# A change to a kernel

A Trainium2 kernel in raw Bass. Each change is traced through the code before it is run; then its result is given, and at the end why.

## The inputs

From the reference program:

~~~python
kernel_name = 'mk_adaln_d1_jaxref_r4_f00bca'
_drawn_inputs = setup_inputs
def setup_inputs(seed: int=0):
    np.random.seed(seed)
    _w = jnp.asarray
    def _L0_attn_setup():
        import jax, jax.numpy as jnp
        import numpy as np
        EPS = 1e-08
        def _combine(c1, c2):
            a1, b1 = c1
            a2, b2 = c2
            return (a1 * a2, a2 * b1 + b2)
        key = jax.random.key(seed)
        ks = jax.random.split(key, 5)
        B, S, D = (4, 512, 256)
        H = 2 * D
        x = jax.random.normal(ks[0], (B, S, D), dtype=jnp.float32)
        rms_scale = jnp.ones((D,), dtype=jnp.float32)
        split_scale = jax.random.uniform(ks[1], (D,), dtype=jnp.float32)
        W_K = jax.random.normal(ks[2], (D, H), dtype=jnp.float32) * D ** (-0.5)
        W_ugg = jax.random.normal(ks[3], (D, 3 * H), dtype=jnp.float32) * D ** (-0.5)
        W_out = jax.random.normal(ks[4], (H, D), dtype=jnp.float32) * H ** (-0.5)
        return {'x': x, 'rms_scale': rms_scale, 'split_scale': split_scale, 'W_K': W_K, 'W_ugg': W_ugg, 'W_out': W_out}
    _L0_attn_in = _L0_attn_setup()
    def _L0_ffn_setup():
        import jax, jax.numpy as jnp
        import numpy as np
        N_EMBED = 256
        FFN_HIDDEN = 1024
        NUM_EXPERTS = 8
        TOP_K = 2
        key = jax.random.key(seed)
        ks = jax.random.split(key, 8)
        d, f, E = (N_EMBED, FFN_HIDDEN, NUM_EXPERTS)
        s_d = 1.0 / np.sqrt(d)
        s_f = 1.0 / np.sqrt(f)
        return {'x': jax.random.normal(ks[0], (2, 512, d), dtype=jnp.float32), 'Wg': jax.random.uniform(ks[1], (d, E), jnp.float32, -s_d, s_d), 'bg': jax.random.uniform(ks[2], (E,), jnp.float32, -s_d, s_d), 'W1': jax.random.uniform(ks[3], (E, d, f), jnp.float32, -s_d, s_d), 'b1': jax.random.uniform(ks[4], (E, f), jnp.float32, -s_d, s_d), 'W2': jax.random.uniform(ks[5], (E, f, d), jnp.float32, -s_f, s_f), 'b2': jax.random.uniform(ks[6], (E, d), jnp.float32, -s_f, s_f)}
    _L0_ffn_in = _L0_ffn_setup()
    _L0_c = _w((lambda *s: np.random.randn(*s).astype(np.float32) * 0.05)(4, 256))
    _L0_wmod = _w((lambda *s: np.random.randn(*s).astype(np.float32) * 0.05)(256, 6 * 256) * 256 ** (-0.5))
    _d = {'L0_attn_x': _L0_attn_in['x'], 'L0_attn_rms_scale': _L0_attn_in['rms_scale'], 'L0_attn_split_scale': _L0_attn_in['split_scale'], 'L0_attn_W_K': _L0_attn_in['W_K'], 'L0_attn_W_ugg': _L0_attn_in['W_ugg'], 'L0_attn_W_out': _L0_attn_in['W_out'], 'L0_ffn_Wg': _L0_ffn_in['Wg'], 'L0_ffn_bg': _L0_ffn_in['bg'], 'L0_ffn_W1': _L0_ffn_in['W1'], 'L0_ffn_b1': _L0_ffn_in['b1'], 'L0_ffn_W2': _L0_ffn_in['W2'], 'L0_ffn_b2': _L0_ffn_in['b2'], 'L0_c': _L0_c, 'L0_wmod': _L0_wmod}
    _x0 = _d['L0_attn_x']
    _d['L0_attn_x'] = jax.random.normal(jax.random.fold_in(jax.random.key(seed), 1), (4, 1024, 256), dtype=_x0.dtype)
    del _x0
    return _d
def setup_inputs(seed=0):
    import zlib
    import numpy as np
    out = dict(_drawn_inputs(seed))
    spreads = {'L0_attn_rms_scale': (1.0, 0.6)}
    factors = {'L0_attn_split_scale': 4.433,
     'L0_attn_W_K': 8.0,
     'L0_ffn_bg': 8.0,
     'L0_ffn_b1': 25.42,
     'L0_ffn_b2': 8.0}
    for name, (base, spread) in spreads.items():
        noise = np.random.default_rng([zlib.crc32(name.encode()), seed]).standard_normal(out[name].shape)
        drawn = base * np.exp(spread * noise) if base else spread * noise
        out[name] = jnp.asarray(drawn.astype(out[name].dtype))
    for name, factor in factors.items():
        out[name] = (out[name] * factor).astype(out[name].dtype)
    return out
~~~

## The kernel

This version passes the check below. Parts that the changes do not touch are left out, as marked.

~~~python
from contextlib import ExitStack
import concourse.bass as bass
from concourse import mybir
F32 = mybir.dt.float32
F32R = mybir.dt.float32r
BF16 = mybir.dt.bfloat16
I32 = mybir.dt.int32
ALU = mybir.AluOpType
ACT = mybir.ActivationFunctionType
AX = mybir.AxisListType.X
D = 256
H = 512
E = 8
FF = 1024
NF = FF // 128
T = 512
TE = 256
MW = 8
DW = D + MW
NG = 8
NB = 4
TOK = NG * T
CAP = TOK
MAGIC = 0x5F3759DF
KINDS = (("in_gated", 2), ("u_gated", 1), ("k_ready", 0), ("out_gated", 3))
X_LOADED = ("x_loaded0", "x_loaded1", "x_loaded2")
SEMAPHORES = (
    "x_loaded0", "x_loaded1", "x_loaded2", "wk_loaded", "wugg_loaded", "wout_loaded", "wmod_loaded", "wmod2_loaded",
    "vec_loaded", "gate_loaded", "b2_loaded", "const_made", "iota_made", "vec_turned", "vec_copied", "c_sigmoid",
    "c_silu", "scale_made", "mod_made", "mod0_copied", "mod_copied", "mod_guarded", "mod_written", "mod_loaded0",
    "mod_loaded1", "mod_loaded2", "zero_made", "pads_zeroed", "w_high", "w_low", "wout_high", "wout_low", "b1_copied",
    "x_stats", "x_scaled", "h_ready", "h_squared", "rms_ready", "xn_ready", "xn_turned", "xn_high", "xn_low",
    "h_gated", "main_done", "in_gated", "k_ready", "out_gated", "u_gated", "w_ready", "scanned",
    "o_gated", "o_high", "o_low", "o_low_last", "projected", "y_added", "x2_ready", "x2_stored0", "x2_stored1",
    "x2_stats", "x2_scaled", "x2_scaled_last", "h2_ready", "h2_ready_last", "h2_turned", "h2t_copied", "logits_done",
    "chosen", "ranked", "ranks_read", "places_ready", "sent0", "sent1", "sent2", "counted", "late_ready",
# ... lines 37 to 44 stand in the diff
    out_rows = out.rearrange("b s d -> (b s) d")
    Xd = nc.dram_tensor("disp_x", (E * CAP + E * 256, DW), F32, kind="Internal").ap()
    Xm = Xd.rearrange("r (q c) -> (r q) c", c=MW)
    modd = nc.dram_tensor("mod_rows", (NB, 6 * D), F32, kind="Internal").ap()
    def rows(t, g):
        return t[g * T:(g + 1) * T, :].rearrange("(j p) d -> p j d", p=128)
    with ExitStack() as ctx:
        def sb(stack, name, shape, dt=F32):
            return stack.enter_context(nc.sbuf_tensor(name, shape, dt))
        h2all = sb(ctx, "h2all", [128, 4 * NG, DW])
        wraw0 = sb(ctx, "wraw", [128, 4096])
        mb = sb(ctx, "mb", [128, 3, 6 * D])
        x2b = sb(ctx, "x2b", [128, 2, 4, D])
        ident = sb(ctx, "ident", [128, 128])
        upper = sb(ctx, "upper", [128, 128], BF16)
        ones = sb(ctx, "ones", [128, 128], BF16)
        zcol = sb(ctx, "zcol", [128, 1])
        vrow = sb(ctx, "vrow", [76, 128])
        vT = sb(ctx, "vT", [128, 76])
        sv = sb(ctx, "sv", [128, 2])
        sgc = sb(ctx, "sgc", [128, 8])
        scT = sb(ctx, "scT", [128, 2, NB])
        wg = sb(ctx, "wg", [128, 2, E])
        bgb = sb(ctx, "bgb", [128, E])
        ioi = sb(ctx, "ioi", [128, 210], I32)
# ... lines 70 to 85 left out
        pos = sb(ctx, "pos", [128, 2, 4 * NG], I32)
# ... lines 87 to 91 left out
        prei = sb(ctx, "prei", [128, 2, E], I32)
        nf = sb(ctx, "nf", [128, 2, E])
        few = sb(ctx, "few", [128, 1], I32)
        gl = sb(ctx, "gl", [128, 1])
        lateint = sb(ctx, "lateint", [1, 1], I32)
        ncmp = sb(ctx, "ncmp", [128, 2, E, 14])
        kf2 = sb(ctx, "kf2", [128, 2, E])
        kpk = sb(ctx, "kpk", [128, 2], I32)
        kf = sb(ctx, "kf", [128, E])
        nmint = sb(ctx, "nmint", [128, E], I32)
        tp = [ctx.enter_context(nc.psum_tensor(f"tp{i}", [128, 512], F32)) for i in range(2)]
        mm = [ctx.enter_context(nc.psum_tensor(f"mm{i}", [128, 512], F32)) for i in range(4)]
        yb = [ctx.enter_context(nc.psum_tensor(f"yb{i}", [128, 512], F32)) for i in range(2)]
# ... lines 105 to 119 left out
            cy = sb(p1, "cy", [128, 4])
            og = sb(p1, "og", [128, 2, T])
            oh = sb(p1, "oh", [128, 3, T], F32R)
            ol = sb(p1, "ol", [128, 3, T], F32R)
            h2T = sb(p1, "h2T", [128, 2, T])
        with ExitStack() as p2:
            SH = [None, None]
            SL = [None, None]
            for i in range(2):
                SH[i] = sb(p2, f"SH{i}", [128, 4096], F32R)
                SL[i] = sb(p2, f"SL{i}", [128, 4096], F32R)
            xin = sb(p2, "xin", [128, 2, DW])
            xm = sb(p2, "xm", [128, 2, MW])
            tokb = sb(p2, "tokb", [128, 2], I32)
            wsl = sb(p2, "wsl", [128, 3, 2, 2])
            wB = sb(p2, "wB", [128, 2])
            nom = sb(p2, "nom", [128, 2])
            gbr = sb(p2, "gbr", [128, 2, D])
            fh = sb(p2, "fh", [128, 2, TE], F32R)
            fl = sb(p2, "fl", [128, 2, TE], F32R)
            h32 = sb(p2, "h32", [128, 2, TE])
# ... lines 141 to 146 stand in the diff
        modr = x2f[0:NB, 0:6 * D]
        mtmp = x2f[0:NB, 6 * D:8 * D].rearrange("p (a d) -> p a d", a=2)
        h2f = h2all[:, :, :].rearrange("p a d -> p (a d)")
        wmod_sb = h2f[:, 0:12 * D].rearrange("p (c n) -> p c n", c=2)
        wo_raw = h2f[:, 12 * D:16 * D].rearrange("p (c n) -> p c n", c=4)
        zfill = h2all[:, 31, :]
        wraw = [wraw0[:, :], h2f[:, 0:4096]]
        wat = wraw[0].rearrange("p (c n) -> p c n", c=2)
        em8 = iof[:, 0:32].rearrange("p (j e) -> p j e", j=4)
        ebase = iof[:, 32:64].rearrange("p (j e) -> p j e", j=4)
        thr = iof[:, 64:176].rearrange("p (e m) -> p e m", e=E)
        tq = iof[:, 176:178]
        nom0 = iof[:, 178:180]
        p32 = iof[:, 196:204].rearrange("p (h i) -> p h i", h=2)
        dump = iof[:, 180:196].rearrange("p (j e) -> p j e", j=2)
        S = {name: ctx.enter_context(nc.semaphore("s_" + name)) for name in SEMAPHORES}
        own = {"dve_a": 0, "dve_b": 0, "dve_c": 0, "act_own": 0, "pool_own": 0}
        def past(e, name, n):
            if n > 0:
                e.wait_ge(S[name], n)
        def bc(ap, j):
            return ap.unsqueeze(1).to_broadcast([128, j, ap.shape[-1]])
# ... lines 169 to 184 left out
        def mod(b, n):
            return mb[:, b % 3, n * D:(n + 1) * D]
# ... lines 187 to 230 left out
        def counter(e, engine, names):
            rl = {k: e.alloc_register(f"{engine}_{k}") for k in names}
            for r in rl.values():
                e.reg_mov(r, 0)
            def due(name, by):
                e.reg_add(rl[name], rl[name], by)
                e.wait_ge(S[name], rl[name])
                if engine in ("pool", "sp"):
                    e.sem_inc(S["tick_" + engine], 1)
            return rl, due
        def pads_put(e, n):
            for j in range(2):
                e.indirect_dma_start(out=Xm, out_offset=bass.IndirectOffsetOnAxis(ap=prei[:, j, n:n + 1], axis=0),
                                     in_=prem[:, j, :], in_offset=None).then_inc(S["pads_sent1" if n else "pads_sent0"], 16)
        def sp_program(e):
# ... lines 246 to 258 left out
            e.dma_start(wmod_sb[:, :, 0:512], wmod[:, 0:512].rearrange("(c p) n -> p c n", p=128))\
                .then_inc(S["wmod_loaded"], 16)
            e.dma_start(wat[:, :, 0:H], W_K.rearrange("(c p) n -> p c n", p=128)).then_inc(S["wk_loaded"], 16)
            e.dma_start(wmod_sb[:, :, 512:1536], wmod[:, 512:1536].rearrange("(c p) n -> p c n", p=128))\
                .then_inc(S["wmod2_loaded"], 16)
            e.dma_start(wat[:, :, H:4 * H], W_ugg.rearrange("(c p) n -> p c n", p=128)).then_inc(S["wugg_loaded"], 16)
            e.dma_start(wo_raw, W_out.rearrange("(c p) n -> p c n", p=128)).then_inc(S["wout_loaded"], 16)
            e.dma_start(wg[:, :, :], Wg.rearrange("(c p) n -> p c n", p=128)).then_inc(S["gate_loaded"], 16)
            e.dma_start(bgb[:, :], bg.partition_broadcast(128)).then_inc(S["gate_loaded"], 16)
            e.dma_start(xb[:, 1, :, :], rows(x_rows, 1)).then_inc(S["x_loaded1"], 16)
            e.dma_start(xb[:, 2, :, :], rows(x_rows, 2)).then_inc(S["x_loaded2"], 16)
            e.wait_ge(S["mod_guarded"], 1)
            e.dma_start(modd, modr).then_inc(S["mod_written"], 16)
            e.wait_ge(S["mod_written"], 16)
            e.dma_start(mb[:, 0, 2 * D:6 * D], modd[0, 2 * D:6 * D].partition_broadcast(128))\
                .then_inc(S["mod_loaded0"], 16)
            for b in range(1, 3):
                e.dma_start(mb[:, b, :], modd[b, :].partition_broadcast(128)).then_inc(S[f"mod_loaded{b}"], 16)
            e.wait_ge(S["zero_made"], 1)
            for n in range(E):
                e.dma_start(Xd[n * CAP:n * CAP + 128, :], zfill).then_inc(S["pads_zeroed"], 16)
            e.wait_ge(S["w_low"], 4)
# ... lines 281 to 293 stand in the diff
            e.wait_ge(S["x2_scaled"], NG - 1)
            e.wait_ge(S["x2_scaled_last"], 1)
            e.wait_ge(S["x2_stored0"], 16 * (NG // 2))
            e.wait_ge(S["x2_stored1"], 16 * (NG // 2))
            e.dma_start(b2b[:, :, :].rearrange("p e d -> p (e d)"),
                        b2.rearrange("e d -> (e d)").partition_broadcast(128)).then_inc(S["b2_loaded"], 16)
            r_pos, r_at, r_last = (e.alloc_register("sp_" + k) for k in ("pos", "at", "last"))
            rl, due = counter(e, "sp", ("rows_turned", "meta_copied"))
            def load(rows_of):
                due("rows_turned", 2)
                due("meta_copied", 1)
                for j in range(2):
                    e.dma_start(xin[:, j, :], rows_of(j)).then_inc(S["rows_loaded"], 16)
            r_late = e.alloc_register("sp_late")
            e.wait_ge(S["late_ready"], 1)
            e.reg_load(r_late, lateint[0:1, 0:1])
            e.reg_mov(r_last, CAP - 128)
            e.wait_ge(S["sent0"], 16 * 8 * 4)
            e.wait_ge(S["sent1"], 16 * 8 * 2)
            e.wait_ge(S["pads_sent0"], 32)
            with e.If_ne(r_late, 0):
                e.wait_ge(S["sent2"], 16 * 8 * 2)
                e.wait_ge(S["counts_ready"], 1)
                e.reg_load(r_last, nmint[0:1, 0:1])
            e.sem_inc(S["rows_turned"], 2)
            e.sem_inc(S["meta_copied"], 1)
            for n in range(E):
# ... lines 321 to 324 left out
                e.reg_mov(r_pos, 0)
                def rows_of(j):
                    e.reg_alu(r_at, r_pos, r_last, ALU.min)
                    e.reg_add(r_at, r_at, n * CAP)
                    e.reg_add(r_pos, r_pos, 128)
                    return Xd[bass.ds(e.snap(r_at, min_val=0, max_val=E * CAP - 128), 128), :]
                def tile(first, parts):
                    load(rows_of)
                    if first and n == 0:
                        e.wait_ge(S["counts_ready"], 2)
                        e.reg_load(r_last, nmint[0:1, n:n + 1])
                    if first and n + 2 < E:
# ... lines 337 to 348 left out
        def pool_program(e):
# ... lines 350 to 375 left out
            e.iota(prem[:, :, 4].bitcast(I32), [[128, 2]], base=0, channel_multiplier=1).then_inc(S["meta_made"], 1)
            e.iota(prem[:, :, 5].bitcast(I32), [[0, 2]], base=5, channel_multiplier=0).then_inc(S["meta_made"], 1)
            e.wait_ge(S["vec_copied"], 1)
            e.tensor_tensor(sv[:, :], vT[:, 64:66], vT[:, 66:68], ALU.mult).then_inc(S["scale_made"], 1)
            e.wait_ge(S["c_sigmoid"], 1)
            e.tensor_tensor(scT[:, :, :].rearrange("p c b -> p b c"), vT[:, 68:76].rearrange("p (b c) -> p b c", b=NB),
                            sgc[:, :].rearrange("p (b c) -> p b c", b=NB), ALU.mult).then_inc(S["c_silu"], 1)
            e.wait_ge(S["iota_made"], 6 + E // 2)
            e.tensor_copy(iof[:, 0:196], ioi[:, 0:196]).then_inc(S["iota_made"], 1)
            def token_columns():
# ... lines 386 to 389 left out
                e.iota(h2all[:, :, D + 4].bitcast(I32), [[128, 4 * NG]], base=0, channel_multiplier=1)\
                    .then_inc(S["meta_made"], 1)
                e.iota(h2all[:, :, D + 5].rearrange("p (b t) -> p b t", b=NB).bitcast(I32), [[6, NB], [0, 8]], base=5,
                       channel_multiplier=0).then_inc(S["meta_made"], 1)
            def ln1_modulate(g):
# ... lines 395 to 401 left out
                link(e, e.tensor_tensor(hg, hg, bc(mod(b, 1), 4), ALU.mult), "pool_own")
                e.tensor_tensor(hg, hg, bc(mod(b, 0), 4), ALU.add).then_inc(S["h_ready"], 1)
# ... lines 404 to 407 left out
            def gate_y(g):
# ... lines 409 to 411 left out
                e.tensor_tensor(x2b[:, g % 2, :, :], x2b[:, g % 2, :, :], bc(mod(b, 2), 4), ALU.mult)\
                    .then_inc(S["h_gated"], 1)
            def ln2_modulate(g):
# ... lines 415 to 417 left out
                link(e, e.tensor_tensor(hv, hv, bc(mod(b, 4), 4), ALU.mult), "pool_own")
                e.tensor_tensor(hv, hv, bc(mod(b, 3), 4), ALU.add).then_inc(S["h2_ready"], 1)
            def send(g, half):
# ... lines 421 to 425 left out
                for j in range(4 * g + 2 * half, 4 * g + 2 * half + 2):
                    for p in (pos[:, 0, :], pos[:, 1, :]):
                        e.indirect_dma_start(out=Xd, out_offset=bass.IndirectOffsetOnAxis(ap=p[:, j:j + 1], axis=0),
                                             in_=h2all[:, j, :], in_offset=None).then_inc(S[name], 16)
# ... lines 430 to 440 left out
                low_of_o(4 * g)
                if 2 <= g < NG - 1:
                    ln2_modulate(g - 2)
                if g == 3:
                    e.wait_ge(S["pad_places"], 1)
                    e.wait_ge(S["pads_zeroed"], 16 * E)
                    pads_put(e, 0)
                if g >= 1:
                    gate_y(g - 1)
                low_of_o(4 * g + 1)
                if g >= 3:
                    send(g - 3, 0)
                low_of_o(4 * g + 2)
            g = NG - 1
            send(g - 3, 1)
            ln2_modulate(g - 1)
            send(g - 2, 0)
            send(g - 2, 1)
            for q in range(5, 8):
                split_low(e, 0, q)
            send(g - 1, 0)
# ... lines 462 to 468 stand in the diff
                due("meta_copied", 1)
                for j in range(2):
                    e.indirect_dma_start(out=gbr[:, j, :], out_offset=None, in_=modd.rearrange("b (n d) -> (b n) d", d=D),
                                         in_offset=bass.IndirectOffsetOnAxis(ap=xm[:, j, 5:6].bitcast(I32), axis=0))\
# ... lines 473 to 481 stand in the diff
            gather()
            e.wait_ge(S["pad_places"], 2)
            e.wait_ge(S["few_ready"], 1)
            r_few = e.alloc_register("pool_few")
            e.reg_load(r_few, few[0:1, 0:1])
            with e.If_ne(r_few, 0):
                for n in range(1, E):
                    pads_put(e, n)
                e.wait_ge(S["pads_sent1"], 32 * (E - 1))
            e.sem_inc(S["pads_done"], 1)
            for n in range(E):
                def tile(first, parts):
                    if first and n + 1 < E:
# ... lines 495 to 509 stand in the diff
                e.wait_ge(S[("wk_loaded", "wugg_loaded")[part]], 16)
                e.wait_ge(S["scale_made"], 1)
                e.activation(WH[:, k, cols], wat[:, k, cols], ACT.Copy, scale=sv[:, k:k + 1]).then_inc(S["w_high"], 1)
            def mod_rows(n):
                e.wait_ge(S["mod_made"], n + 3)
                e.activation(modr[:, n * 512:(n + 1) * 512], mm[n][0:NB, :], ACT.Copy).then_inc(S["mod_copied"], 1)
            def ln1_scale(g):
                e.wait_ge(S["x_stats"], g + 1)
                past(e, "y_added", g - 2)
                for j in range(4):
                    i = e.activation(hb[:, g % 3, j, :], xb[:, g % 3, j, :], ACT.Identity,
                                     scale=rsn[:, g % 2, 0, j:j + 1], bias=rsn[:, g % 2, 1, j:j + 1])
                i.then_inc(S["x_scaled"], 1)
            def ln1_square(g):
                e.wait_ge(S["h_ready"], g + 1)
                past(e, "xn_turned", 2 * g)
                past(e, "rms_ready", g - 1)
                for j in range(4):
                    i = e.activation(xnb[:, j, :], hb[:, g % 3, j, :], ACT.Square, accum_out=ss[:, g % 2, j:j + 1])
                i.then_inc(S["h_squared"], 1)
            def ln1_xn(g):
# ... lines 531 to 539 left out
            def gates(g, hc):
# ... lines 541 to 546 left out
                link(e, e.activation(kb[:, hc, 0:1], kb[:, hc, T:T + 1] if g % 2 else zcol[:, :], ACT.Copy), "act_own")
# ... lines 548 to 636 left out
            rl, due = counter(e, "act", ("layer1_done", "hidden_low", "layer2_done", "rows_turned"))
            def part():
                for k in range(2):
                    due("rows_turned", 1)
                    e.activation(fh[:, k, :], tp[k][:, 0:TE], ACT.Copy).then_inc(S["rows_high"], 1)
            e.reg_mov(rl["rows_turned"], 2)
            e.sem_inc(S["gelu_done"], 4)
# ... lines 644 to 648 left out
            for n in range(E):
                def tile(first, parts):
                    c_ = slice(0, 128 * parts)
                    for f in range(NF):
                        due("layer1_done", 1)
                        due("hidden_low", 1)
                        due("layer2_done", 1)
                        bias = b1T[:, n * NF + f:n * NF + f + 1]
                        e.activation(h32[:, f % 2, c_], mm[f % 4][:, c_], ACT.Gelu_apprx_tanh, bias=bias)
                        e.activation(hh[:, f, c_], mm[f % 4][:, c_], ACT.Gelu_apprx_tanh, bias=bias)\
                            .then_inc(S["gelu_done"], 1)
                        if first and n + 1 < E and f >= 4:
# ... lines 661 to 663 left out
        def pe_program(e):
# ... lines 665 to 692 left out
            def project(g, hc):
# ... lines 694 to 700 left out
                for j in range(4):
                    o = yb[j // 2][:, (j % 2) * D:(j % 2 + 1) * D]
# ... lines 703 to 707 left out
            def turn_h2(g):
                e.wait_ge(S["h2_ready"], min(g + 1, NG - 1))
# ... lines 710 to 729 left out
            def rank(g):
# ... lines 731 to 742 left out
                e.matmul(o, ones[:, :], bc(csum[:, :], 4), start=False, stop=True,
# ... lines 744 to 749 left out
            for to, c0 in ((mm[3], D), (yb[0], 0)):
# ... lines 751 to 775 left out
                    rank(g - 3)
                if last:
                    turn_h2(g - 2)
                main(g, 2)
                project(g, 0)
                if last:
                    logits(g - 2)
                main_part(g, 3, 0)
                if not last:
                    turn_xn(g + 1)
                main_part(g, 3, 1)
                project(g, 1)
            g = NG - 1
            rank(g - 2)
            project(g, 2)
            project(g, 3)
            turn_h2(g - 1)
            logits(g - 1)
            turn_h2(g)
            rank(g - 1)
            logits(g)
# ... lines 797 to 803 stand in the diff
                    for j in range(2):
                        i = e.transpose(tp[k][:, j * 128:(j + 1) * 128], xin[:, j, k * 128:(k + 1) * 128], ident[:, :])
                    i.then_inc(S["rows_turned"], 1)
            e.reg_mov(rl["hidden_low"], 2)
            e.sem_inc(S["layer2_done"], NF)
            turn()
            ks = []
            for n in range(E):
                s = n % 2
                w1h, w1l = (t[s][:, 0:2048].rearrange("p (c n) -> p c n", c=2) for t in (SH, SL))
                w2h, w2l = (t[s][:, 2048:4096].rearrange("p (c n) -> p c n", c=NF) for t in (SH, SL))
                split_done(e, n)
                def layer1(f, parts):
                    due("gelu_done", 1)
                    for k in range(2):
                        for t, (a, b) in enumerate(((w1h, fh), (w1h, fl), (w1l, fh))):
                            i = e.matmul(mm[f % 4][:, 0:TE], a[:, k, f * 128:(f + 1) * 128], b[:, k, :],
                                         start=(k == 0 and t == 0), stop=(k == 1 and t == 2))
# ... lines 822 to 828 stand in the diff
                            i = e.matmul(yb[0][:, j * D:(j + 1) * D], a[:, f, j * 128:(j + 1) * 128], b[:, f, :],
                                         start=(f == 0 and j == 0 and t == 0), stop=(f == NF - 1 and t == 2),
                                         skip_group_check=True)
                    i.then_inc(S["layer2_done"], 1)
                def tile(first, parts):
                    due("rows_low", 2)
                    for f in range(NF):
                        layer1(f, parts)
                        if f >= 4:
                            layer2(f - 4, parts)
                    layer2(NF - 4, parts)
                    if first and n == 0:
                        e.wait_ge(S["counts_ready"], 2)
                        ks.extend(counts_of(e))
                    turn()
                    for f in range(NF - 3, NF):
                        layer2(f, parts)
                tiles(e, ks, n, tile)
        def dve_program(e):
            def rsqrt(v, y, a):
                yield from lk(e, e.tensor_scalar(a.bitcast(I32), v.bitcast(I32), 1, None, ALU.logical_shift_right), "dve_a")
                yield from lk(e, e.tensor_scalar(y.bitcast(I32), a.bitcast(I32), -1, MAGIC, ALU.mult, ALU.add), "dve_a")
                for _ in range(3):
                    yield from lk(e, e.tensor_tensor(a, y, y, ALU.mult), "dve_a")
                    yield from lk(e, e.scalar_tensor_tensor(a, a, -0.5, v, ALU.mult, ALU.mult), "dve_a")
                    yield from lk(e, e.scalar_tensor_tensor(y, a, 1.5, y, ALU.add, ALU.mult), "dve_a")
            def moments(src, q, y, free, free_n, ready):
                for j in range(4):
                    i = e.bn_stats(bst[:, q, j, :], src[:, j, :])
                yield from lk(e, i, "dve_a")
                for j in range(4):
                    i = e.bn_aggr(mv[:, q, j, :], bst[:, q, j, :])
                yield from lk(e, i, "dve_a")
                v, a = nt[:, 2 * q, :], nt[:, 2 * q + 1, :]
                yield from lk(e, e.tensor_scalar(v, mv[:, q, :, 1], 1e-5, None, ALU.add), "dve_a")
                past(e, free, free_n)
                yield from rsqrt(v, y[:, 0, :], a)
                e.scalar_tensor_tensor(y[:, 1, :], mv[:, q, :, 0], -1.0, y[:, 0, :], ALU.mult, ALU.mult)\
# ... lines 867 to 870 left out
            def ln1_norm(g):
                e.wait_ge(S["h_squared"], g + 1)
                v, y, a, d = (nt[:, q, :] for q in range(4, 8))
                yield from lk(e, e.tensor_scalar(v, ss[:, g % 2, :], 1.0 / D, 1e-34, ALU.mult, ALU.max), "dve_a")
                yield from rsqrt(v, y, a)
                yield from lk(e, e.tensor_tensor(d, v, y, ALU.mult), "dve_a")
                yield from lk(e, e.tensor_scalar(d, d, 1e-8, None, ALU.add), "dve_a")
                past(e, "xn_ready", g - 1)
                e.reciprocal(rin[:, g % 2, :], d).then_inc(S["rms_ready"], 1)
            def weights_low(part, k):
                cols = kinds_of(part)
                e.wait_ge(S["w_high"], 2 * part + k + 1)
                e.scalar_tensor_tensor(WL[:, k, cols], wat[:, k, cols], sv[:, k:k + 1], WH[:, k, cols].bitcast(F32),
                                       ALU.mult, ALU.subtract).then_inc(S["w_low"], 1)
            def mod_guards():
                def guard(n, t, name):
                    m = modr[:, n * D:(n + 1) * D]
                    yield from lk(e, e.scalar_tensor_tensor(t, m, -1.0, m, ALU.mult, ALU.max), name)
                    yield from lk(e, e.tensor_scalar(m, m, 0.0, 2.0, ALU.is_ge, ALU.mult), name)
                    yield from lk(e, e.tensor_scalar(t, t, 0.25, None, ALU.max), name)
                    yield from lk(e, e.scalar_tensor_tensor(m, m, -1.0, t, ALU.add, ALU.mult), name)
# ... lines 892 to 895 left out
                weave(guard(2, mtmp[:, 0, :], "dve_a"), guard(5, mtmp[:, 1, :], "dve_b"))
                e.sem_inc(S["mod_guarded"], 1)
# ... lines 898 to 902 left out
            def recur(g, hc):
# ... lines 904 to 906 left out
                e.tensor_tensor(ub[:, :], mm[1][:, :], sgi[:, n % 2, :], ALU.mult).then_inc(S["u_gated"], 1)
                e.wait_ge(S["k_ready"], n + 1)
                e.wait_ge(S["u_gated"], n + 1)
                e.scalar_tensor_tensor(ub[:, :], kb[:, hc, 1:T + 1], 1.0, ub[:, :], ALU.subtract, ALU.mult)\
                    .then_inc(S["w_ready"], 1)
                e.wait_ge(S["w_ready"], n + 1)
                e.tensor_tensor_scan(ob[:, :], kb[:, hc, 0:T], ub[:, :], cy[:, hc:hc + 1] if g % 2 else 0.0,
                                     ALU.mult, ALU.add).then_inc(S["scanned"], 1)
                e.wait_ge(S["scanned"], n + 1)
                if g % 2 == 0:
                    link(e, e.tensor_copy(cy[:, hc:hc + 1], ob[:, T - 1:T]), "dve_a")
                e.wait_ge(S["out_gated"], n + 1)
                past(e, "o_low", n - 1)
                e.tensor_tensor(og[:, n % 2, :], ob[:, :], sgo[:, n % 2, :], ALU.mult).then_inc(S["o_gated"], 1)
            def add_y(g):
# ... lines 922 to 925 left out
                for q in range(2):
                    i = e.tensor_tensor(x2b[:, g % 2, 2 * q:2 * q + 2, :], hb[:, g % 3, 2 * q:2 * q + 2, :],
                                        yb[q][:, :].rearrange("p (j d) -> p j d", j=2), ALU.subtract)
# ... lines 929 to 936 left out
            def top2(g):
# ... lines 938 to 942 left out
                def first(src, mx, to):
                    yield from lk(e, e.tensor_tensor(rt[:, 0, :, :], src, wide(mx), ALU.is_equal), "dve_b")
                    yield from lk(e, e.tensor_tensor(rt[:, 0, :, :], rt[:, 0, :, :], em8, ALU.mult), "dve_b")
                    yield from lk(e, e.tensor_reduce(rmin[:, :], rt[:, 0, :, :], AX, ALU.min), "dve_b")
                    yield from lk(e, e.tensor_tensor(to, em8, wide(rmin[:, :]), ALU.is_equal), "dve_b")
                yield from lk(e, e.tensor_tensor(Lg[:, :, :], at_logits(g).rearrange("p (j e) -> p j e", j=4),
                                                 bc(bgb[:, :], 4), ALU.add), "dve_b")
                yield from lk(e, e.tensor_reduce(m1, Lg[:, :, :], AX, ALU.max), "dve_b")
                yield from first(Lg[:, :, :], m1, sel1)
                yield from lk(e, e.scalar_tensor_tensor(rt[:, 1, :, :], sel1, -3e38, Lg[:, :, :], ALU.mult, ALU.add), "dve_b")
                yield from lk(e, e.tensor_reduce(m2, rt[:, 1, :, :], AX, ALU.max), "dve_b")
                yield from first(rt[:, 1, :, :], m2, sel2)
# ... lines 955 to 960 left out
            def gate_weights(g):
                hm = h2all[:, 4 * g:4 * g + 4, :]
                e.wait_ge(S["gate_sigmoid"], g + 1)
                yield from lk(e, e.tensor_scalar(exw[:, :, :], sgw[:, :, :], -1.0, 1.0, ALU.mult, ALU.add), "dve_c")
                yield from lk(e, e.reciprocal(exw[:, :, :], exw[:, :, :]), "dve_c")
                yield from lk(e, e.tensor_tensor(exw[:, :, :], sgw[:, :, :], exw[:, :, :], ALU.mult), "dve_c")
                yield from lk(e, e.tensor_reduce(wsum[:, 0, :], exw[:, :, 0:E], AX, ALU.add), "dve_c")
                yield from lk(e, e.scalar_tensor_tensor(wsum[:, 1, :], wsum[:, 0, :], 1e-8, exw[:, :, E],
                                                        ALU.mult, ALU.add), "dve_c")
                yield from lk(e, e.tensor_scalar(wsum[:, 1, :], wsum[:, 1, :], 1.0, None, ALU.add), "dve_c")
                yield from lk(e, e.reciprocal(hm[:, :, D], wsum[:, 1, :]), "dve_c")
                e.tensor_tensor(hm[:, :, D + 1], exw[:, :, E], hm[:, :, D], ALU.mult).then_inc(S["weights_ready"], 1)
            def place(g):
# ... lines 974 to 983 left out
                yield from lk(e, e.tensor_tensor(rt[:, 3, :, :], rt[:, 2, :, :], sel1, ALU.mult), "dve_b")
                hm = h2all[:, 4 * g:4 * g + 4, :]
                e.wait_ge(S["meta_made"], 7)
                yield from lk(e, e.tensor_reduce(hm[:, :, D + 2], rt[:, 3, :, :], AX, ALU.add), "dve_b")
                yield from lk(e, e.tensor_tensor(rt[:, 3, :, :], rt[:, 2, :, :], sel2, ALU.mult), "dve_b")
                yield from lk(e, e.tensor_reduce(hm[:, :, D + 3], rt[:, 3, :, :], AX, ALU.add), "dve_b")
# ... lines 990 to 992 left out
                yield from lk(e, e.tensor_reduce(kf[:, :], selb[:, :, :].rearrange("p j e -> p e j"), AX, ALU.add), "dve_b")
                e.tensor_tensor(csum[:, :], csum[:, :], kf[:, :], ALU.add).then_inc(S["counted"], 1)
            def pads_go(n0, n1):
                t, x_, v = (prex[:, q, :, n0:n1] for q in range(1, 4))
                dmp = dump[:, :, n0:n1]
                link(e, e.tensor_tensor(t, x_, dmp, ALU.subtract), "dve_a")
                link(e, e.tensor_tensor(t, t, v, ALU.mult), "dve_a")
                link(e, e.tensor_tensor(t, t, dmp, ALU.add), "dve_a")
                e.tensor_scalar(prei[:, :, n0:n1], t, float(DW // MW), float(D // MW), ALU.mult, ALU.add)\
                    .then_inc(S["pad_places"], 1)
            def pads():
                x_, v = prex[:, 2, :, :], prex[:, 3, :, :]
                link(e, e.tensor_tensor(x_, rt[:, 2, 0:2, :], tq.unsqueeze(2).to_broadcast([128, 2, E]), ALU.subtract),
                     "dve_a")
                link(e, e.tensor_tensor(v, x_, ebase[:, 0:2, :], ALU.is_ge), "dve_a")
                link(e, e.scalar_tensor_tensor(v, selb[:, 0:2, :], 0.5, v, ALU.is_lt, ALU.mult), "dve_a")
                pads_go(0, 1)
            def pads_where():
                a, x_, v = (prex[:, q, :, :] for q in (0, 2, 3))
                link(e, e.tensor_tensor(a, ebase[:, 0:2, :], bc(nf[:, 0, :], 2), ALU.add), "dve_a")
                link(e, e.tensor_tensor(a, x_, a, ALU.is_ge), "dve_a")
                link(e, e.tensor_tensor(v, v, a, ALU.mult), "dve_a")
                pads_go(1, E)
            def counts():
                e.wait_ge(S["total_counted"], 1)
                link(e, e.tensor_copy(nf[:, 0, :], yb[1][:, 0:E]), "dve_a")
                link(e, e.tensor_scalar(nf[:, 1, :], nf[:, 0, :], -128.0, None, ALU.add), "dve_a")
                e.tensor_scalar(nmint[:, :], nf[:, 1, :], 0.0, None, ALU.max).then_inc(S["counts_ready"], 1)
                link(e, e.tensor_tensor(ncmp[:, :, :, :], nf[:, :, :].unsqueeze(3).to_broadcast([128, 2, E, 14]),
                                        thr.unsqueeze(1).to_broadcast([128, 2, E, 14]), ALU.is_gt), "dve_a")
                link(e, e.tensor_reduce(kf2[:, :, :], ncmp[:, :, :, :], AX, ALU.add), "dve_a")
                link(e, e.scalar_tensor_tensor(kf2[:, 0, :], kf2[:, 0, :], 2.0, kf2[:, 1, :], ALU.add, ALU.add), "dve_a")
                link(e, e.tensor_tensor(kf2[:, 0, :], kf2[:, 0, :], iof[:, 196:204], ALU.mult), "dve_a")
                link(e, e.tensor_reduce(kf[:, 0:2], kf2[:, 0, :].rearrange("p (h i) -> p h i", h=2), AX, ALU.add), "dve_a")
                e.tensor_copy(kpk[:, :], kf[:, 0:2]).then_inc(S["counts_ready"], 1)
                link(e, e.tensor_reduce(kf[:, 2:3], nf[:, 1, :], AX, ALU.min), "dve_a")
# ... lines 1029 to 1031 left out
            e.tensor_scalar(mb[:, 0, D:2 * D], mm[3][:, 0:D], 1.0, None, ALU.add).then_inc(S["mod0_copied"], 1)
            e.wait_ge(S["mod_made"], 2)
            e.tensor_copy(mb[:, 0, 0:D], yb[0][:, 0:D]).then_inc(S["mod0_copied"], 1)
            e.wait_ge(S["mod0_copied"], 2)
            e.wait_ge(S["x_scaled"], 1)
            link(e, e.tensor_tensor(hb[:, 0, :, :], hb[:, 0, :, :], bc(mod(0, 1), 4), ALU.mult), "dve_a")
            e.tensor_tensor(hb[:, 0, :, :], hb[:, 0, :, :], bc(mod(0, 0), 4), ALU.add).then_inc(S["h_ready"], 1)
# ... lines 1039 to 1080 left out
            add_y(g)
            e.wait_ge(S["y_added"], NG)
            e.tensor_tensor(x2b[:, g % 2, :, :], x2b[:, g % 2, :, :], bc(mod(g // 2, 2), 4), ALU.mult)\
                .then_inc(S["h_gated"], 1)
            add_x(g)
            weave(ln2_stats(g))
            e.wait_ge(S["x2_stats"], NG)
            for j in range(4):
                i = e.tensor_scalar(h2all[:, 4 * g + j, 0:D], x2b[:, g % 2, j, :], rsn2[:, g % 2, 0, j:j + 1],
                                    rsn2[:, g % 2, 1, j:j + 1], ALU.mult, ALU.add)
            i.then_inc(S["x2_scaled_last"], 1)
            e.wait_ge(S["x2_scaled_last"], 1)
            hv = h2all[:, 4 * g:4 * g + 4, 0:D]
            link(e, e.tensor_tensor(hv, hv, bc(mod(g // 2, 4), 4), ALU.mult), "dve_a")
            e.tensor_tensor(hv, hv, bc(mod(g // 2, 3), 4), ALU.add).then_inc(S["h2_ready_last"], 1)
            weave(top2(g - 1))
            weave(place(g - 1), gate_weights(g - 1))
            for q in range(0, 2):
                split_low(e, 0, q)
            weave(top2(g))
            weave(place(g), gate_weights(g))
# ... lines 1102 to 1108 stand in the diff
            def mark(ins):
                ins.then_inc(S["dve_c"], 1)
            def part():
                for k in range(2):
                    due("rows_high", 1)
                    e.tensor_tensor(fl[:, k, :], tp[k][:, 0:TE], fh[:, k, :].bitcast(F32), ALU.subtract)\
                        .then_inc(S["rows_low"], 1)
            def columns():
# ... lines 1117 to 1123 stand in the diff
            pads_where()
            for n in range(E):
                if n == 0:
                    e.wait_ge(S["b2_loaded"], 16)
                def tile(first, parts):
                    a, b, c_ = (wsl[:, q, :, :] for q in range(3))
                    at = xm[:, :, 2:4]
                    small = {
                        1: lambda: e.tensor_tensor(a, at, nom[:, :].unsqueeze(2).to_broadcast([128, 2, 2]), ALU.is_ge),
                        2: lambda: e.scalar_tensor_tensor(b, at, float((n + 1) * CAP), a, ALU.is_lt, ALU.mult),
# ... lines 1134 to 1139 stand in the diff
                        due("dve_c", 1)
                    for f in range(NF):
                        due("gelu_done", 1)
                        w_ = slice(0, 128 * parts)
                        e.tensor_tensor(hl[:, f, w_], h32[:, f % 2, w_], hh[:, f, w_].bitcast(F32), ALU.subtract)\
                            .then_inc(S["hidden_low"], 1)
                        if f in small:
                            if f > 1:
                                due("dve_c", 1)
                            mark(small[f]())
                        if first and n == 0 and f == 4:
                            ks.extend(counts_of(e))
                        if first and n + 1 < E:
                            if f < 4:
                                split_high(e, n + 1, f)
                            if f in (2, 3, 5, 6):
                                split_low(e, n + 1, (2, 3, 5, 6).index(f))
                    if first and n + 1 < E:
# ... lines 1158 to 1176 stand in the diff
        @block.sync
        def _(e):
            sp_program(e)
        @block.gpsimd
        def _(e):
            pool_program(e)
        @block.scalar
        def _(e):
            act_program(e)
        @block.tensor
        def _(e):
            pe_program(e)
        @block.vector
        def _(e):
            dve_program(e)
INPUTS = ("L0_attn_x", "L0_attn_rms_scale", "L0_attn_split_scale", "L0_attn_W_K", "L0_attn_W_ugg", "L0_attn_W_out",
          "L0_ffn_Wg", "L0_ffn_bg", "L0_ffn_W1", "L0_ffn_b1", "L0_ffn_W2", "L0_ffn_b2", "L0_c", "L0_wmod")
def kernel(**inputs):
    import numpy as np
    import concourse.bacc as bacc
    from concourse.bass_utils import run_bass_kernel_spmd as run
# ... lines 1198 to 1207 left out
~~~

## The check

Each version is built for the chip and then run in the instruction-level simulator with its race detector on. The run must end, and the outputs must be finite and agree with the reference within bounds. A version can fail by a data race, a semaphore race, a deadlock, NaN or inf, wrong values, a read of memory that it has not written, or a refusal by the build. The simulator fills memory that was never written with NaN and refuses most reads of bytes that still belong to an earlier tile. The race detector takes semaphore waits and drains, with what follows from them, as order. Queue order serves between TensorE's matmuls and transposes, except in the row-tile case below; on another engine it does not order a compute instruction's write after an earlier compute instruction's read, whatever the distance. It also counts as data races, when nothing orders them, two engines on one PSUM bank and 32-partition quadrant, reads included; two matmuls from different row tiles of one tiling mode into one bank and quadrant; and two Pool instructions in which different Q7 cores both read or both write the same 16 partitions, the cores being counted from each operand's start partition. A wait on an engine's compute instruction covers its earlier compute instructions. Most reads of SBUF or PSUM bytes last written under another tensor's name are refused, padding included.

## Change 1, to the kernel above

~~~diff
--- before.py
+++ after.py
@@ -37,8 +37,8 @@
     "total_counted", "counts_ready", "gate_diff", "gate_sigmoid", "weights_ready", "pad_places", "pads_sent0",
     "pads_sent1", "few_ready", "pads_done", "meta_made", "meta_copied", "gb_loaded", "tick_pool", "tick_sp",
     "raw_loaded0", "raw_loaded1", "split_high1", "split_high2", "split_low1", "split_low2", "rows_loaded",
-    "rows_turned", "rows_high", "rows_low", "layer1_done", "gelu_done", "hidden_low", "layer2_done", "y_ready",
-    "y_sent", "y_free", "dve_a", "dve_b", "dve_c", "act_own", "pool_own",
+    "rows_turned", "rows_high", "rows_low", "layer1_done", "gelu_done", "hidden_low", "layer2_done", "y_taken",
+    "y_ready", "y_sent0", "y_sent1", "dve_a", "dve_b", "dve_c", "act_own", "pool_own",
 )
 def build(nc, x, rms, split, W_K, W_ugg, W_out, Wg, bg, W1, b1, W2, b2, c, wmod, out):
     x_rows = x.rearrange("b s d -> (b s) d")
@@ -141,6 +141,8 @@
             hh = sb(p2, "hh", [128, NF, TE], F32R)
             hl = sb(p2, "hl", [128, NF, TE], F32R)
             ysb = sb(p2, "ysb", [128, 2, D])
+            ytmp = sb(p2, "ytmp", [128, 2, D])
+            tokn = sb(p2, "tokn", [128, 2], I32)
             b1T = sb(p2, "b1T", [128, E * NF])
         x2f = x2b[:, :, :, :].rearrange("p a j d -> p (a j d)")
         b2b = x2f.rearrange("p (e d) -> p e d", e=E)
@@ -281,13 +283,13 @@
             load_w1(0)
             load_w2(0)
             for g in range(NG):
+                if g == 2:
+                    e.wait_ge(S["h2_ready"], 2)
+                    e.dma_start(mb[:, 0, :], modd[3, :].partition_broadcast(128)).then_inc(S["mod_loaded0"], 16)
                 e.wait_ge(S["x2_ready"], g + 1)
                 e.dma_start(rows(out_rows, g), x2b[:, g % 2, :, :]).then_inc(S[f"x2_stored{g % 2}"], 16)
                 if g + 3 < NG:
                     e.dma_start(xb[:, g % 3, :, :], rows(x_rows, g + 3)).then_inc(S[X_LOADED[g % 3]], 16)
-                if g == 2:
-                    e.wait_ge(S["h2_ready"], 2)
-                    e.dma_start(mb[:, 0, :], modd[3, :].partition_broadcast(128)).then_inc(S["mod_loaded0"], 16)
             e.wait_ge(S["sent0"], 16 * 8 * 4)
             load_w1(1)
             load_w2(1)
@@ -462,7 +464,7 @@
             send(g - 1, 1)
             send(g, 0)
             send(g, 1)
-            rl, due = counter(e, "pool", ("y_ready", "meta_copied", "y_sent", "gb_loaded"))
+            rl, due = counter(e, "pool", ("y_ready", "meta_copied", "y_sent0", "y_sent1", "gb_loaded"))
             e.wait_ge(S["counts_ready"], 2)
             ks = counts_of(e)
             def gather():
@@ -473,9 +475,8 @@
                         .then_inc(S["gb_loaded"], 16)
             def add(j):
                 e.indirect_dma_start(out=out_rows, out_offset=bass.IndirectOffsetOnAxis(ap=tokb[:, j:j + 1], axis=0),
-                                     in_=ysb[:, j, :], in_offset=None, compute_op=ALU.add).then_inc(S["y_sent"], 16)
-            e.sem_inc(S["y_free"], 1)
-            e.reg_mov(rl["y_ready"], 1)
+                                     in_=ysb[:, j, :], in_offset=None, compute_op=ALU.add)\
+                    .then_inc(S["y_sent1" if j else "y_sent0"], 16)
             e.wait_ge(S["x2_stored0"], 16 * (NG // 2))
             e.wait_ge(S["x2_stored1"], 16 * (NG // 2))
             e.reg_mov(rl["meta_copied"], 1)
@@ -495,15 +496,23 @@
                         for q in range(5, 8):
                             split_low(e, n + 1, q)
                     due("y_ready", 1)
+                    if not (first and n == 0):
+                        due("y_sent0", 0)
+                        due("y_sent1", 0)
                     add(0)
+                    if parts == 2:
+                        due("y_ready", 1)
                     gather()
-                    due("y_sent", 16)
                     if parts == 2:
+                        due("y_sent0", 16)
                         add(1)
-                        due("y_sent", 16)
-                    e.sem_inc(S["y_free"], 1)
+                        e.reg_add(rl["y_sent1"], rl["y_sent1"], 16)
+                    else:
+                        e.reg_add(rl["y_sent0"], rl["y_sent0"], 16)
                 tiles(e, ks, n, tile)
             due("gb_loaded", 32)
+            due("y_sent0", 0)
+            due("y_sent1", 0)
         def act_program(e):
             def weights_high(part, k):
                 cols = kinds_of(part)
@@ -797,7 +806,7 @@
             rank(g)
             e.wait_ge(S["counted"], NG)
             e.matmul(yb[1][:, 0:E], ones[:, :], csum[:, :], start=True, stop=True).then_inc(S["total_counted"], 1)
-            rl, due = counter(e, "pe", ("gelu_done", "hidden_low", "y_ready", "rows_loaded", "rows_low"))
+            rl, due = counter(e, "pe", ("gelu_done", "hidden_low", "y_taken", "rows_loaded", "rows_low"))
             def turn():
                 due("rows_loaded", 32)
                 for k in range(2):
@@ -822,7 +831,7 @@
                     i.then_inc(S["layer1_done"], 1)
                 def layer2(f, parts):
                     if f == 0:
-                        due("y_ready", 1)
+                        due("y_taken", 1)
                     due("hidden_low", 1)
                     for j in range(parts):
                         for t, (a, b) in enumerate(((hh, w2h), (hh, w2l), (hl, w2h))):
@@ -1102,7 +1111,7 @@
             for q in range(2, 5):
                 split_low(e, 0, q)
             counts()
-            rl, due = counter(e, "dve", ("gelu_done", "rows_high", "layer2_done", "y_free", "rows_loaded", "gb_loaded", "dve_c"))
+            rl, due = counter(e, "dve", ("gelu_done", "rows_high", "layer2_done", "y_taken", "y_sent0", "y_sent1", "rows_loaded", "gb_loaded", "dve_c"))
             e.reg_mov(rl["gelu_done"], 4)
             e.reg_mov(rl["layer2_done"], NF)
             e.reg_mov(rl["dve_c"], own["dve_c"])
@@ -1117,7 +1126,8 @@
                 due("rows_loaded", 32)
                 e.tensor_copy(xm[:, :, :], xin[:, :, D:DW]).then_inc(S["meta_copied"], 1)
             e.sem_inc(S["hidden_low"], 2)
-            e.sem_inc(S["y_ready"], 1)
+            e.sem_inc(S["y_taken"], 1)
+            e.reg_mov(rl["y_taken"], 1)
             ks = []
             part()
             columns()
@@ -1134,6 +1144,7 @@
                         3: lambda: e.tensor_tensor(c_, b, xm[:, :, 0:2], ALU.mult),
                         4: lambda: e.tensor_reduce(wB[:, :], c_, AX, ALU.add),
                         5: lambda: e.tensor_scalar(nom[:, :], nom[:, :], float(TE), None, ALU.add),
+                        6: lambda: e.tensor_copy(tokn[:, :], xm[:, :, 4].bitcast(I32)),
                     }
                     if first:
                         mark(e.tensor_scalar(nom[:, :], nom0, float(n * CAP), None, ALU.add))
@@ -1158,19 +1169,20 @@
                         split_low(e, n + 1, 4)
                     due("dve_c", 1)
                     part()
-                    due("y_free", 1)
-                    mark(e.tensor_copy(tokb[:, :], xm[:, :, 4].bitcast(I32)))
-                    due("dve_c", 1)
-                    due("gb_loaded", 32)
                     columns()
                     due("layer2_done", NF)
-                    mark(e.tensor_tensor(ysb[:, 0:parts, :], yb[0][:, 0:parts * D].rearrange("p (j d) -> p j d", j=parts),
-                                         bc(b2b[:, n, :], parts), ALU.add))
-                    due("dve_c", 1)
+                    e.tensor_tensor(ytmp[:, 0:parts, :], yb[0][:, 0:parts * D].rearrange("p (j d) -> p j d", j=parts),
+                                    bc(b2b[:, n, :], parts), ALU.add).then_inc(S["y_taken"], 1)
+                    due("gb_loaded", 32)
+                    due("y_taken", 1)
                     for j in range(parts):
-                        i = e.scalar_tensor_tensor(ysb[:, j, :], ysb[:, j, :], wB[:, j:j + 1], gbr[:, j, :],
-                                                   ALU.mult, ALU.mult)
-                    i.then_inc(S["y_ready"], 1)
+                        sent = "y_sent1" if j else "y_sent0"
+                        if not (first and n == 0):
+                            due(sent, 16)
+                        mark(e.tensor_copy(tokb[:, j:j + 1], tokn[:, j:j + 1]))
+                        due("dve_c", 1)
+                        e.scalar_tensor_tensor(ysb[:, j, :], ytmp[:, j, :], wB[:, j:j + 1], gbr[:, j, :],
+                                               ALU.mult, ALU.mult).then_inc(S["y_ready"], 1)
                 tile(True, 2)
                 more_tiles(e, ks, n, tile)
         block = ctx.enter_context(nc.Block())
~~~

### Trace

1. The diff, hunk by hunk.
- Semaphores: `y_sent` and `y_free` go; `y_taken`, `y_sent0`, `y_sent1` come.
- SBUF: `ytmp` [128,2,256] F32 (2048 B per partition) and `tokn` [128,2] I32 (8 B).
- SP: the reload of `mb[:, 0, :]` from `modd[3, :]` moves ahead of `x2_ready` 3.
- Pool: the counter list, a per-`j` semaphore in `add`, and a new order in `tile`; the initial `y_free` and the `y_ready` register start go; two waits are added at the end.
- PE: `layer2(0)` waits on `y_taken`, not `y_ready`.
- DVE: a new counter list; `y_taken` starts at 1 in semaphore and register; `small[6]` copies `xm` column 4 to `tokn`; the tail of `tile` now runs `columns()`, `ytmp`, the `gb_loaded` wait, then per `j` `tokb` and `ysb`.

2. SP move: can the early wait deadlock? `h2_ready` 2 comes from `ln2_modulate(1)`, in Pool's g = 3 trip. `x2_ready` 3 needs group 2's gated y, and `gate_y(2)` stands after `ln2_modulate(1)` in that same trip. So `h2_ready` 2 always preceded `x2_ready` 3, and the old `xb` load of group 5 also came later than it. No new cycle arises.

3. SP move: can a reader of `mb` slot 0 still be running? Batch 0's Pool readers are the `ln1_modulate` calls, `gate_y(0)`, `gate_y(1)` (trip g = 2) and `ln2_modulate(0)` and `(1)`; all stand no later than the instruction that signals 2. DVE's reads for group 0 precede its `h_ready` 1, on which the x2 values of groups 0 and 1 depend. This closes on `e.wait_ge(S["h2_ready"], 2)`.

4. `y_taken`. DVE raises it to 1 and sets its register to 1. PE's first `due("y_taken", 1)` waits for 1. Tile 0's `ytmp` makes it 2; DVE's own `due` waits for 2, and PE's second tile waits for 2 before `yb[0]` is rewritten. The second increment lies behind `layer2_done`, so it cannot serve PE's first wait. PE's bank reuse and DVE's read of `ytmp` are both covered.

5. Pool adds. Tile 0, two parts: wait `y_ready` 1, `add(0)`, wait 2, `gather()`, wait `y_sent0` 16, `add(1)`, register `y_sent1` = 16. Tile 1: `y_ready` 3, then the zero-step waits require `y_sent0` 16 and `y_sent1` 16, so `add(1)` of tile 0 has landed before `add(0)` of tile 1. A one-part tile adds 16 to the `y_sent0` register without waiting, and the next tile's zero-step wait supplies it. The Trainium skill's DMA page says accumulating DMAs on shared bytes need the earlier one's completion semaphore; these waits give it, and the last two cover the end. Each semaphore has only one add in flight.

6. DVE side of `ysb` and `tokb`. Tile 0 skips the wait; tile 1 waits 16 on `y_sent0` for `j` = 0 and 16 on `y_sent1` for `j` = 1. After a one-part tile, `y_sent1` is not advanced on either side, so a later `j` = 1 wait still names the last `add(1)`. The overwrite of `ysb[:, j, :]` and `tokb[:, j:j+1]` is ordered. `y_ready` rises once per `j`, and Pool consumes one per part.

7. DVE's own hazards. Marks at f = 1 to 6 give six `dve_c` increments; five dues at f = 2 to 6 and one after the loop consume them. `small[6]` reading `xm` is thereby complete before `columns()`. The `tokb` copy is waited on at once, so the next write of `tokn` is safe. `wB` and `ytmp`, read by the last `scalar_tensor_tensor`, are rewritten in the next tile after a wait on a later DVE mark, which covers earlier DVE instructions.

8. `gbr`. Pool's `gather()` overwrites both halves. With two parts it comes after the second `y_ready`, hence after both reads; with one part only half 0 is read. The gather for t+1 is behind `y_ready` of t, which is behind DVE's `gb_loaded` wait for t, so the 32-steps do not mix.

9. `xm`. `gather()` takes its index from `xm[:, j, 5:6].bitcast(I32)` and signals `gb_loaded`. `columns()` ends in `e.tensor_copy(xm[:, :, :], xin[:, :, D:DW])`, which rewrites column 5. Formerly the tail read `due("gb_loaded", 32)` and then `columns()`. Now `columns()` stands first and `due("gb_loaded", 32)` stands after `ytmp`. Question: does anything else order the index read before that write?

10. Tile 1 by hand. Pool issues the gather for tile 1 within its tile 0 body, after `y_ready` 2 and after `meta_copied` has counted tile 1's metadata. DVE's last `gb_loaded` wait before tile 1 is 32, for tile 0's gather. During tile 1 DVE waits on `gelu_done`, `dve_c` and `rows_high`, then `rows_loaded` in `columns()`, and writes `xm` with tile 2's metadata. Only later does it wait `gb_loaded` 64, which is tile 1's gather. The `y_sent0` and `y_sent1` waits also stand after that write.

11. Indirect routes. ACT's `gelu_done` and `rows_high` come from PE and `hidden_low`. SP's `load` waits `rows_turned` (PE) and `meta_copied` (DVE) only; no gather completion enters. PE waits `y_taken`, `rows_low`, `rows_loaded`, `gelu_done` and `hidden_low`. None is a Pool signal issued after the gather. Lines 321-324 and 337-348 of SP are left out; `split_low` or `pads_done` signals there could at most relate Pool to some tiles. A middle tile with `first` false, the gather for which is issued in a preceding non-first tile, has no such printed signal.

12. Does it matter whether the index is read by the DMA or by the Q7 cores while they form descriptors? In both cases the reader is on Pool's side and its own signal back is `gb_loaded`. Pool's own queue order does not reach DVE. Time alone separates the two accesses: a whole tile of compute usually passes, so values may well be right, but a detector that takes only waits as order sees an unordered read and write of the same bytes.

13. Remaining places. `tokn` copies I32 to I32 in SBUF on DVE, and `ytmp` takes one PSUM input and one SBUF input; both are legal. `ytmp` is written before each read, and only for the parts read. `columns()` before `ytmp` causes no cycle: SP's next load depends on PE's `turn()` and DVE's previous `meta_copied`. The SBUF growth is about 2 KiB and the total cannot be formed from the printed lines.

14. Weighing. The handshakes of `y_taken`, `y_sent0` and `y_sent1` close, and so does the SP move. The lost order of `xm` between the gather's index read and DVE's `columns()` does not close; it arises in each tile's tail and does not depend on finite timing for a wait-based detector. The forecast is a data race on `xm`.

Verdict before the run: it fails with a data race (chance of passing: 13 in 100).

### Result

The version failed with a data race.

~~~text
RaceCondition: Single-core race (core 0)
WRITE(xm) without proper synchronization with prior op READ(xm) that updates s_gb_loaded to 16, but this WRITE only waited on s_gb_loaded >= 0.
Prior Instruction I-1417 :  PL DMACopy out=[dt.float32@gbr_set:[[512, 128], [1, 256]]] in=[dt.float32@mod_rows_set:[[256, 24], [1, 256]], dt.int32@xm_set+5:[[16, 128], [1, 1]], R[Pool_last_index_1415]] queue=qPoolDynamic mode=Copy oob_is_err=True cce_op=AluOpType.bypass single_packet=False ant_dge_precooked=False  update:S[s_gb_loaded]+=16
Current Instruction I-12148 : DVE TensorCopy wait:S[s_rows_loaded]>=R[DVE_dve_rows_loaded] out=[dt.float32@xm_set:[[16, 128], [1, 16]]] in=[dt.float32@xin_set+256:[[528, 128], [264, 2], [1, 8]]]  update:S[s_meta_copied]++1
~~~

## Trying a fix

Steps 9 and 10 found this: READ(xm) is `gather()`'s index fetch (16 is the first half's `gb_loaded` increment), WRITE(xm) is `columns()`. The detector names tile 0's tail, where DVE had waited only for 0. The `gb_loaded` wait must precede `columns()`; there it still covers `gbr`.

~~~diff
--- before.py
+++ after.py
@@ -1170,9 +1170,9 @@
                     due("dve_c", 1)
                     part()
+                    due("gb_loaded", 32)
                     columns()
                     due("layer2_done", NF)
                     e.tensor_tensor(ytmp[:, 0:parts, :], yb[0][:, 0:parts * D].rearrange("p (j d) -> p j d", j=parts),
                                     bc(b2b[:, n, :], parts), ALU.add).then_inc(S["y_taken"], 1)
-                    due("gb_loaded", 32)
                     due("y_taken", 1)
                     for j in range(parts):
~~~

The wait for 32 more now stands between both index reads of tile t and the write of `xm`. The gather needs only the previous tile's `y_ready` and `meta_copied`, so no cycle arises, and the count of waits is unchanged. `ysb`, `tokb`, `ytmp` and the split send semaphores recount cleanly. Left-out lines and a second, hidden race remain the risk, judged small. Chance of passing: 86 in 100.

The patched version passed the check.

The run confirms that the wait before `columns()` clears the check; the patched version was not run on a chip. It cures the fault. It gives up the overlap of `gather()` with `columns()` and the `ytmp` step, and takes back only that part of the change. The forecast's "needs only" is too narrow: before a later gather Pool also meets `due("y_sent0", 0)` and `due("y_sent1", 0)`, but those adds wait on nothing later from DVE.

## Why change 1 failed

Between a Pool-issued DMA and a DVE instruction, the check takes only waits and drains, with what follows from them, as order. The overview page of the Trainium skill likewise calls unsynchronised access between engines a real hazard. Before the change, `due("gb_loaded", 32)` stood just before `columns()`. A chip could gather a wrong gate row if the index were fetched late. A tile of compute lies between, so it might seldom happen (not run).

The trace in hindsight. The forecast was right. Step 9 raised the deciding doubt and steps 10 to 12 followed it. Step 10 worked the case one tile later than the reported one, by the same mechanism. Step 11 leaned on left-out SP lines; the result shows that nothing there orders the reported pair. The patched version passes with the `y_taken`, `y_sent0` and `y_sent1` handshakes and the moved `mb` load unchanged, which agrees with steps 2 to 8, though no run tested those hunks alone. The trace named no second fault, and none showed.

To carry over. When a wait on an indirect DMA's semaphore is moved later, check the buffer that holds its index as well as its destination: every rewrite of the index must be ordered after the DMA that reads it, by that wait or by another wait or drain from which the order follows. This includes a DMA issued before the loop.
